# A change to a kernel

A Trainium2 kernel in raw Bass. Each change is traced through the code before it is run; then its result is given, and at the end why.

## The inputs

The reference program's inputs, by name, type and shape:

~~~text
x: float32 [16, 128, 128]
cond_1024: float32 [16, 128]
L0_cond_Wx: float32 [128, 512]
L0_cond_Wh: float32 [128, 512]
L0_cond_b: float32 [512]
L0_attn_W_theta: float32 [32, 128]
L0_attn_W_phi: float32 [32, 128]
L0_attn_W_g: float32 [128, 128]
L0_cond2_Wx: float32 [128, 512]
L0_cond2_Wh: float32 [128, 512]
L0_cond2_b: float32 [512]
L0_ffn_W1: float32 [128, 512]
L0_ffn_b1: float32 [512]
L0_ffn_W2: float32 [512, 128]
L0_ffn_b2: float32 [128]
~~~

## The kernel

This version passes the check below.

~~~python
import math
from contextlib import ExitStack
import concourse.bass as bass
from concourse import mybir
def build(nc, x, cond, l1_wx, l1_wh, l1_b, w_theta, w_phi, w_g,
          l2_wx, l2_wh, l2_b, f_w1, f_b1, f_w2, f_b2, out):
    f32 = mybir.dt.float32
    ALU = mybir.AluOpType
    ACT = mybir.ActivationFunctionType
    NB, T, D = x.shape
    H = D
    LAT = w_theta.shape[0]
    P = 128
    CH = P // NB
    NCH = T // CH
    ITER = NCH // 2
    STEPS = 2 * CH
    NJ = f_w1.shape[1] // P
    FILL = 2
    GI, GF, GO, GG = range(4)
    FIG = [GG, GF, GI]
    SC_OUT = 1.0 / math.sqrt(D) / 8.0
    ctx = ExitStack()
    with ctx:
        def sb(name, shape, dt=f32):
            return ctx.enter_context(nc.sbuf_tensor(name, shape, dt))
        def ps(name):
            return ctx.enter_context(nc.psum_tensor(name, [P, 512], f32))
        def sem(name):
            return ctx.enter_context(nc.semaphore(name))
        x_rows = sb("x_rows", [P, NCH, D])
        xT = sb("xT", [P, NCH + 1, P])
        x2T = sb("x2T", [P, NCH + 1, P])
        ident = sb("ident", [P, P])
        ones = sb("ones", [P, P])
        wx = [sb(f"wx{n}", [P, 4 * H]) for n in (1, 2)]
        wh = [sb(f"wh{n}", [P, 4 * H]) for n in (1, 2)]
        bias = [sb(f"bias{n}", [P, 4 * H]) for n in (1, 2)]
        cond_rows = sb("cond_rows", [NB, H])
        h0 = sb("h0", [P, NB])
        wtp = sb("wtp", [P, 2, D])
        wg_rows = sb("wg_rows", [P, D])
        proj = sb("proj", [P, 2, D])
        w1 = sb("w1", [P, NJ * P])
        w2 = sb("w2", [P, NJ, D])
        b1 = sb("b1", [P, NJ])
        b2 = sb("b2", [P, D])
        gates = sb("gates", [P, 2, 4 * NB])
        ogate = sb("ogate", [P, NB])
        prods = sb("prods", [P, 2 * NB])
        tanhc = sb("tanhc", [P, NB])
        ring = sb("ring", [P, STEPS, NB])
        hist = sb("hist", [P, NCH, P])
        hpg = sb("hpg", [P, 2, 2, 2 * D])
        pb = sb("pb", [P, NB, D])
        xin = sb("xin", [P, 2, P])
        xres = sb("xres", [P, 2, P])
        relu = sb("relu", [P, NJ, P])
        y_sb = sb("y_sb", [P, 2, D])
        fig = [ps("fig0"), ps("fig1")]
        ob = [ps("ob0"), ps("ob1")]
        bankU, bankV, bankY, bankW = ps("bankU"), ps("bankV"), ps("bankY"), ps("bankW")
        s_id = sem("s_id")
        s_w1l = sem("s_w1l")
        s_w2l = sem("s_w2l")
        s_x0 = sem("s_x0")
        s_xr = sem("s_xr")
        s_setA = sem("s_setA")
        s_setB = sem("s_setB")
        s_scale = sem("s_scale")
        s_tr = sem("s_tr")
        quad_done = sem("quad_done")
        h0_done = sem("h0_done")
        proj_done = sem("proj_done")
        fig_ready = [sem("fig_ready1"), sem("fig_ready2")]
        o_ready = [sem("o_ready1"), sem("o_ready2")]
        gates_done = [sem("gates_done1"), sem("gates_done2")]
        tanh_done = [sem("tanh_done1"), sem("tanh_done2")]
        prod_done = [sem("prod_done1"), sem("prod_done2")]
        c_ready = [sem("c_ready1"), sem("c_ready2")]
        h_ready = [sem("h_ready1"), sem("h_ready2")]
        hist_saved = [sem("hist_saved0"), sem("hist_saved1")]
        a_mm1 = sem("a_mm1")
        a_cp1 = sem("a_cp1")
        a_mm2 = sem("a_mm2")
        a_cp2 = sem("a_cp2")
        a_mm3 = sem("a_mm3")
        x2_done = sem("x2_done")
        xin_loaded = [sem("xin_loaded0"), sem("xin_loaded1")]
        xres_loaded = [sem("xres_loaded0"), sem("xres_loaded1")]
        xp_done = sem("xp_done")
        u_ready = sem("u_ready")
        relu_done = sem("relu_done")
        y_ready = sem("y_ready")
        y_copied = sem("y_copied")
        y_stored = [sem("y_stored0"), sem("y_stored1")]
        block = ctx.enter_context(nc.Block())
        def gate_cols(g):
            return slice(g * H, (g + 1) * H)
        x_tb = x.rearrange("b (c t) d -> t b c d", t=CH)
        out_tb = out.rearrange("b (c t) d -> c t b d", t=CH)
        @block.sync
        def _(sp):
            sp.dma_start(cond_rows[:], cond).then_inc(s_x0, 16)
            for t in range(CH):
                sp.dma_start(x_rows[NB * t:NB * t + NB, :, :], x_tb[t]).then_inc(s_xr, 16)
            sp.sem_inc(hist_saved[0], 16)
            sp.sem_inc(hist_saved[1], 16)
            with sp.Fori(0, ITER) as i:
                for half in range(2):
                    sp.wait_ge(h_ready[0], i * STEPS + (CH * (half + 1) + 1))
                    sp.dma_start(hist[:, bass.ds(i * 2 + half, 1), :],
                                 ring[:, CH * half:CH * half + CH, :].rearrange("p t b -> p (t b)").unsqueeze(1)
                                 ).then_inc(hist_saved[half], 16)
            sp.wait_ge(x2_done, NB)
            sp.dma_start(xin[:, 0, :], x2T[:, 0, :]).then_inc(xin_loaded[0], 16)
            sp.wait_ge(s_setB, 2)
            sp.dma_start(xres[:, 1, :], x2T[:, NCH, :]).then_inc(xres_loaded[1], 16)
            sp.sem_inc(y_stored[0], 16)
            sp.sem_inc(y_stored[1], 32)
            def bring(i, half):
                c = i * 2 + half
                if not (isinstance(c, int) and c == 0):
                    sp.wait_ge(y_ready, c)
                sp.dma_start(xres[:, half:half + 1, :], x2T[:, bass.ds(c, 1), :]).then_inc(xres_loaded[half], 16)
                if not (isinstance(c, int) and c == 0):
                    sp.wait_ge(xp_done, c)
                sp.dma_start(xin[:, 1 - half:2 - half, :], x2T[:, bass.ds(c + 1, 1), :]).then_inc(xin_loaded[1 - half], 16)
            def store(c, slot, count):
                sp.wait_ge(y_copied, count + 1)
                sp.dma_start(out_tb[c], y_sb[:, slot, :]).then_inc(y_stored[slot], 16)
            bring(0, 0)
            bring(0, 1)
            store(0, 0, 2)
            with sp.Fori(1, ITER) as i:
                bring(i, 0)
                c1 = sp.snap(i * 2 - 1)
                sp.wait_ge(y_copied, c1 + 3)
                sp.dma_start(out_tb[bass.ds(c1, 1)].rearrange("o t b d -> (o t) b d"), y_sb[:, 1, :]).then_inc(y_stored[1], 16)
                bring(i, 1)
                c2 = sp.snap(i * 2)
                sp.wait_ge(y_copied, c2 + 3)
                sp.dma_start(out_tb[bass.ds(c2, 1)].rearrange("o t b d -> (o t) b d"), y_sb[:, 0, :]).then_inc(y_stored[0], 16)
            store(NCH - 1, 1, NCH + 1)
            for slot in range(2):
                sp.wait_ge(y_stored[slot], 16 * (NCH // 2 + 1 + slot))
        @block.gpsimd
        def _(pool):
            nc.gpsimd.memset(ident[:], 0.0).then_inc(s_id, 1)
            pool.wait_ge(s_id, 1)
            nc.gpsimd.affine_select(out=ident[:], in_=ident[:], compare_op=ALU.not_equal, fill=1.0, base=0,
                                    pattern=[[-1, P]], channel_multiplier=1).then_inc(s_id, 1)
            nc.gpsimd.memset(bias[1][:], 0.0).then_inc(s_setA, 1)
            nc.gpsimd.memset(wtp[:], 0.0).then_inc(s_setA, 1)
            pool.wait_ge(s_setA, 2)
            pool.dma_start(bias[1][0:1, :], l2_b.unsqueeze(0)).then_inc(s_w2l, 16)
            pool.dma_start(wtp[0:LAT, 0, :], w_theta).then_inc(s_w2l, 16)
            pool.dma_start(wtp[0:LAT, 1, :], w_phi).then_inc(s_w2l, 16)
            pool.dma_start(wg_rows[:], w_g).then_inc(s_w2l, 16)
            pool.dma_start(wx[1][:], l2_wx).then_inc(s_w2l, 16)
            pool.dma_start(wh[1][:], l2_wh).then_inc(s_w2l, 16)
            pool.dma_start(w1[:], f_w1).then_inc(s_w2l, 16)
            pool.dma_start(w2[:], f_w2.rearrange("(j p) d -> p j d", p=P)).then_inc(s_w2l, 16)
            pool.dma_start(b1[:], f_b1.rearrange("(j p) -> p j", p=P), allow_slow_non_contiguous=True).then_inc(s_w2l, 16)
            pool.dma_start(b2[:], f_b2.unsqueeze(0).broadcast_to([P, D])).then_inc(s_w2l, 16)
            nc.gpsimd.memset(xT[:, NCH, :], 0.0).then_inc(s_setB, 1)
            nc.gpsimd.memset(x2T[:, NCH, :], 0.0).then_inc(s_setB, 1)
            pool.wait_ge(s_w2l, 160)
            for n, src in enumerate((wx[1], wh[1], bias[1])):
                by = 0.5 if n == 1 else 1.0
                nc.gpsimd.tensor_scalar(src[:, 0:3 * H], src[:, 0:3 * H], 0.5 * by, None, ALU.mult).then_inc(s_setB, 1)
                if n == 1:
                    nc.gpsimd.tensor_scalar(src[:, 3 * H:], src[:, 3 * H:], by, None, ALU.mult).then_inc(s_setB, 1)
            nc.gpsimd.tensor_scalar(w1[:], w1[:], 0.5, None, ALU.mult).then_inc(s_setB, 1)
        SETB = 2 + 4 + 1
        @block.tensor
        def _(pe):
            def project_gate(layer, p, g, rhs):
                if g == GO:
                    dst = ob[p][:, 0:P]
                    first = True
                else:
                    k = FIG.index(g)
                    dst = fig[p][:, 0:3 * P].rearrange("p (t g b) -> p t g b", g=3, b=NB)[:, :, k, :]
                    first = k == 0
                r = rhs.rearrange("p (t b) -> p t b", b=NB) if g != GO else rhs
                o = ones[:, :].rearrange("p (t b) -> p t b", b=NB) if g != GO else ones[:, :]
                nc.tensor.matmul(dst, wx[layer][:, gate_cols(g)], r, start=first, stop=False, skip_group_check=True)
                return nc.tensor.matmul(dst, bias[layer][:, gate_cols(g)], o, start=False, stop=False,
                                        skip_group_check=True)
            def step(layer, s, count):
                p, t = s // CH, s % CH
                prev = ring[:, (s - 1) % STEPS, :]
                pe.wait_ge(h_ready[layer], count)
                for k, g in enumerate(FIG):
                    c0 = (3 * t + k) * NB
                    last = nc.tensor.matmul(fig[p][:, c0:c0 + NB], wh[layer][:, gate_cols(g)], prev,
                                            start=False, stop=True, skip_group_check=True)
                last.then_inc(fig_ready[layer], 1)
                nc.tensor.matmul(ob[p][:, NB * t:NB * t + NB], wh[layer][:, gate_cols(GO)], prev,
                                 start=False, stop=True, skip_group_check=True).then_inc(o_ready[layer], 1)
            pe.wait_ge(s_id, 2)
            pe.wait_ge(s_x0, 16)
            nc.tensor.transpose(bankW[:, 0:NB], cond_rows[:], ident[0:NB, 0:NB]).then_inc(s_tr, 1)
            pe.wait_ge(s_xr, 16 * CH)
            for q in range(NCH // 4):
                bank = (bankU, bankV)[q % 2]
                if q >= 2:
                    pe.wait_ge(quad_done, q - 1)
                for c in range(4):
                    last = nc.tensor.transpose(bank[:, c * P:c * P + P], x_rows[:, 4 * q + c, :], ident[:])
                last.then_inc(s_tr, 1)
            pe.wait_ge(quad_done, 1)
            pe.wait_ge(s_scale, 6)
            for g in FIG + [GO]:
                project_gate(0, 0, g, xT[:, 0, :])
            pe.wait_ge(quad_done, NCH // 4)
            pe.wait_ge(h0_done, 1)
            pe.wait_ge(s_setB, 1)
            with pe.Fori(0, ITER) as i:
                for s in range(STEPS):
                    p, t = s // CH, s % CH
                    step(0, s, i * STEPS + (s + 1))
                    if t < 4:
                        g = (FIG + [GO])[t]
                        rhs = xT[:, bass.ds(i * 2 + (p + 1), 1), :].rearrange("p c n -> p (c n)")
                        project_gate(0, 1 - p, g, rhs)
                    else:
                        for _ in range(FILL):
                            nc.tensor.matmul(bankW[:, 0:P], ones[:], ident[:], start=True, stop=True)
            pe.wait_ge(s_w2l, 160)
            nc.tensor.matmul(bankU[:, 0:P], wtp[:, 1, :], wtp[:, 0, :], start=True, stop=True).then_inc(s_tr, 1)
            nc.tensor.transpose(bankV[:, 0:P], wg_rows[:], ident[:]).then_inc(s_tr, 1)
            pe.wait_ge(proj_done, 2)
            for half in range(2):
                pe.wait_ge(hist_saved[half], 16 * ITER + 16)
            hist_b = hist[:].rearrange("p c (t b) -> p b (c t)", b=NB)
            mm1 = [bankU, bankV]
            for pair in range(NB // 2):
                if pair >= 2:
                    pe.wait_ge(a_cp1, pair - 1)
                for k in range(2):
                    last = nc.tensor.matmul(mm1[pair % 2][:, 256 * k:256 * k + 256], hist_b[:, 2 * pair + k, :],
                                            proj[:].rearrange("p a n -> p (a n)"), start=True, stop=True)
                last.then_inc(a_mm1, 1)
                if pair >= 1:
                    q = pair - 1
                    pe.wait_ge(a_cp1, q + 1)
                    if q >= 2:
                        pe.wait_ge(a_cp2, q - 1)
                    for k in range(2):
                        last = nc.tensor.matmul((bankY, bankW)[q % 2][:, P * k:P * k + P], hpg[:, q % 2, k, 0:D],
                                                hpg[:, q % 2, k, D:2 * D], start=True, stop=True)
                    last.then_inc(a_mm2, 1)
            q = NB // 2 - 1
            pe.wait_ge(a_cp1, q + 1)
            pe.wait_ge(a_cp2, q - 1)
            for k in range(2):
                last = nc.tensor.matmul((bankY, bankW)[q % 2][:, P * k:P * k + P], hpg[:, q % 2, k, 0:D],
                                        hpg[:, q % 2, k, D:2 * D], start=True, stop=True)
            last.then_inc(a_mm2, 1)
            for b in range(NB):
                pe.wait_ge(a_cp2, b // 2 + 1)
                if b >= 2:
                    pe.wait_ge(x2_done, b - 1)
                nc.tensor.matmul((bankU, bankV)[b % 2][:, 0:P], pb[:, b, :], hist_b[:, b, :],
                                 start=True, stop=True).then_inc(a_mm3, 1)
            pe.wait_ge(s_setB, SETB)
            pe.wait_ge(xin_loaded[0], 16)
            for g in FIG + [GO]:
                last = project_gate(1, 0, g, xin[:, 0, :])
            last.then_inc(xp_done, 1)
            def ffn_up(half, j):
                return nc.tensor.matmul((bankU, bankV)[j // 2][:, P * (j % 2):P * (j % 2) + P],
                                        w1[:, j * P:j * P + P],
                                        ring[:, CH * half:CH * half + CH, :].rearrange("p t b -> p (t b)"),
                                        start=True, stop=True)
            def ffn_down(j):
                return nc.tensor.matmul(bankY[:, 0:D], relu[:, j, :], w2[:, j, :], start=False, stop=(j == NJ - 1))
            def residual(half):
                return nc.tensor.matmul(bankY[:, 0:D], xres[:, half, :], ident[:], start=True, stop=False)
            with pe.Fori(0, ITER) as i:
                for s in range(STEPS):
                    p, t = s // CH, s % CH
                    step(1, s, i * STEPS + (s + 1))
                    c = i * 2 + p
                    if t == 0:
                        for j in range(2):
                            last = ffn_up(1 - p, j)
                        last.then_inc(u_ready, 1)
                    if t == 1:
                        for j in range(2, 4):
                            last = ffn_up(1 - p, j)
                        last.then_inc(u_ready, 1)
                    if t == 2:
                        pe.wait_ge(xres_loaded[1 - p], i * 16 + 16)
                        pe.wait_ge(y_copied, c + 1)
                        residual(1 - p)
                    if t == 3:
                        pe.wait_ge(relu_done, c * 4 + 2)
                        ffn_down(0)
                        ffn_down(1)
                    if t == 4:
                        pe.wait_ge(relu_done, c * 4 + 4)
                        ffn_down(2)
                        ffn_down(3).then_inc(y_ready, 1)
                    if t == 5:
                        pe.wait_ge(xin_loaded[1 - p], i * 16 + 16 * (p + 1))
                        project_gate(1, 1 - p, FIG[0], xin[:, 1 - p, :])
                    if t == 6:
                        project_gate(1, 1 - p, FIG[1], xin[:, 1 - p, :])
                    if t == 7:
                        project_gate(1, 1 - p, FIG[2], xin[:, 1 - p, :])
                        project_gate(1, 1 - p, GO, xin[:, 1 - p, :]).then_inc(xp_done, 1)
            pe.wait_ge(h_ready[1], T + 1)
            for j in range(4):
                last = ffn_up(1, j)
                if j % 2:
                    last.then_inc(u_ready, 1)
            pe.wait_ge(xres_loaded[1], 16 * (ITER + 1))
            pe.wait_ge(y_copied, NCH + 1)
            residual(1)
            for j in range(4):
                if j % 2 == 0:
                    pe.wait_ge(relu_done, 4 * NCH + 2 + j)
                last = ffn_down(j)
            last.then_inc(y_ready, 1)
        @block.scalar
        def _(act):
            act.dma_start(wx[0][:], l1_wx).then_inc(s_w1l, 16)
            act.dma_start(wh[0][:], l1_wh).then_inc(s_w1l, 16)
            act.wait_ge(s_scale, 1)
            act.dma_start(bias[0][0:1, :], l1_b.unsqueeze(0)).then_inc(s_w1l, 16)
            act.wait_ge(s_id, 2)
            nc.scalar.activation(tanhc[:, 0:1], ident[:, 0:1], ACT.Tanh)
            act.wait_ge(s_tr, 1)
            nc.scalar.mul(h0[:], bankW[:, 0:NB], 2.0).then_inc(h0_done, 1)
            def step(layer, s, n):
                p, t = s // CH, s % CH
                n1 = n + 1
                act.wait_ge(fig_ready[layer], n1)
                nc.scalar.activation(gates[:, s % 2, NB:4 * NB], fig[p][:, 3 * NB * t:3 * NB * (t + 1)],
                                     ACT.Tanh).then_inc(gates_done[layer], 1)
                act.wait_ge(o_ready[layer], n1)
                nc.scalar.activation(ogate[:], ob[p][:, NB * t:NB * t + NB], ACT.Tanh).then_inc(tanh_done[layer], 1)
                act.wait_ge(c_ready[layer], n1)
                nc.scalar.activation(tanhc[:], gates[:, (s + 1) % 2, 0:NB], ACT.Tanh,
                                     scale=0.5).then_inc(tanh_done[layer], 1)
            with act.Fori(0, ITER) as i:
                for s in range(STEPS):
                    step(0, s, i * STEPS + s)
            act.wait_ge(s_tr, 2 + NCH // 4)
            nc.scalar.mul(proj[:, 0, :], bankU[:, 0:P], SC_OUT).then_inc(proj_done, 1)
            act.wait_ge(s_tr, 3 + NCH // 4)
            nc.scalar.copy(proj[:, 1, :], bankV[:, 0:P]).then_inc(proj_done, 1)
            for pair in range(NB // 2):
                act.wait_ge(a_mm1, pair + 1)
                if pair >= 2:
                    act.wait_ge(a_mm2, pair - 1)
                nc.scalar.copy(hpg[:, pair % 2, :, :].rearrange("p a n -> p (a n)"),
                               (bankU, bankV)[pair % 2][:, :]).then_inc(a_cp1, 1)
            with act.Fori(0, ITER) as i:
                for s in range(STEPS):
                    step(1, s, i * STEPS + s)
        @block.vector
        def _(dve):
            nc.vector.memset(bias[0][:], 0.0).then_inc(s_scale, 1)
            nc.vector.memset(ones[:], 1.0).then_inc(s_scale, 1)
            nc.vector.memset(gates[:, 0, 0:NB], 0.0)
            dve.wait_ge(s_w1l, 48)
            for n, src in enumerate((wx[0], wh[0], bias[0])):
                by = 0.5 if n == 1 else 1.0
                nc.vector.tensor_scalar(src[:, 0:3 * H], src[:, 0:3 * H], 0.5 * by, None, ALU.mult).then_inc(s_scale, 1)
                if n == 1:
                    nc.vector.tensor_scalar(src[:, 3 * H:], src[:, 3 * H:], by, None, ALU.mult).then_inc(s_scale, 1)
            dve.wait_ge(h0_done, 1)
            nc.vector.tensor_copy(ring[:, STEPS - 1, :], h0[:]).then_inc(h_ready[0], 1)
            for q in range(NCH // 4):
                dve.wait_ge(s_tr, 2 + q)
                nc.vector.tensor_copy(xT[:, 4 * q:4 * q + 4, :].rearrange("p c n -> p (c n)"),
                                      (bankU, bankV)[q % 2][:, :]).then_inc(quad_done, 1)
            def step(layer, s, n, extra_wait=None):
                p = s % 2
                n1 = n + 1
                dve.wait_ge(gates_done[layer], n1)
                nc.vector.scalar_tensor_tensor(out=prods[:], in0=gates[:, p, 2 * NB:4 * NB], scalar=1.0,
                                               in1=gates[:, p, 0:2 * NB], op0=ALU.add,
                                               op1=ALU.mult).then_inc(prod_done[layer], 1)
                dve.wait_ge(prod_done[layer], n1)
                nc.vector.scalar_tensor_tensor(out=gates[:, 1 - p, 0:NB], in0=prods[:, 0:NB], scalar=0.5,
                                               in1=prods[:, NB:2 * NB], op0=ALU.mult,
                                               op1=ALU.add).then_inc(c_ready[layer], 1)
                if extra_wait:
                    dve.wait_ge(*extra_wait)
                dve.wait_ge(tanh_done[layer], n * 2 + 2)
                nc.vector.scalar_tensor_tensor(out=ring[:, s, :], in0=ogate[:], scalar=1.0, in1=tanhc[:],
                                               op0=ALU.add, op1=ALU.mult).then_inc(h_ready[layer], 1)
            with dve.Fori(0, ITER) as i:
                for s in range(STEPS):
                    step(0, s, i * STEPS + s, (hist_saved[s // CH], i * 16 + 16) if s % CH == 0 else None)
            dve.wait_ge(hist_saved[1], 16 * ITER + 16)
            nc.vector.tensor_copy(ring[:, STEPS - 1, :], h0[:]).then_inc(h_ready[1], 1)
            nc.vector.memset(gates[:, 0, 0:NB], 0.0)
            for pair in range(NB // 2):
                dve.wait_ge(a_mm2, pair + 1)
                nc.vector.tensor_copy(pb[:, 2 * pair:2 * pair + 2, :].rearrange("p a n -> p (a n)"),
                                      (bankY, bankW)[pair % 2][:, 0:2 * P]).then_inc(a_cp2, 1)
            xb = xT[:, 0:NCH, :].rearrange("p c (t b) -> p b (c t)", b=NB)
            x2b = x2T[:, 0:NCH, :].rearrange("p c (t b) -> p b (c t)", b=NB)
            for b in range(NB):
                dve.wait_ge(a_mm3, b + 1)
                nc.vector.tensor_tensor(out=x2b[:, b, :], in0=(bankU, bankV)[b % 2][:, 0:P], in1=xb[:, b, :],
                                        op=ALU.add).then_inc(x2_done, 1)
            dve.wait_ge(s_setB, SETB)
            dve.sem_inc(y_copied, 1)
            def relu_block(j):
                nc.vector.tensor_scalar(relu[:, j, :], (bankU, bankV)[j // 2][:, P * (j % 2):P * (j % 2) + P],
                                        b1[:, j:j + 1], 0.0, ALU.add, ALU.max).then_inc(relu_done, 1)
            with dve.Fori(0, ITER) as i:
                for s in range(STEPS):
                    p, t = s // CH, s % CH
                    step(1, s, i * STEPS + s)
                    c = i * 2 + p
                    if t == 0:
                        dve.wait_ge(u_ready, c * 2 + 1)
                        relu_block(0)
                    if t == 1:
                        relu_block(1)
                        dve.wait_ge(u_ready, c * 2 + 2)
                        relu_block(2)
                    if t == 2:
                        relu_block(3)
                    if t == 5:
                        dve.wait_ge(y_stored[1 - p], i * 16 + 16)
                        dve.wait_ge(y_ready, c + 1)
                        nc.vector.tensor_tensor(out=y_sb[:, 1 - p, :], in0=bankY[:, 0:D], in1=b2[:],
                                                op=ALU.add).then_inc(y_copied, 1)
            for j in range(4):
                if j % 2 == 0:
                    dve.wait_ge(u_ready, 2 * NCH + 1 + j // 2)
                relu_block(j)
            dve.wait_ge(y_stored[1], 16 * ITER + 16)
            dve.wait_ge(y_ready, NCH + 1)
            nc.vector.tensor_tensor(out=y_sb[:, 1, :], in0=bankY[:, 0:D], in1=b2[:], op=ALU.add).then_inc(y_copied, 1)
_INS = ['x', 'cond_1024', 'L0_cond_Wx', 'L0_cond_Wh', 'L0_cond_b', 'L0_attn_W_theta', 'L0_attn_W_phi', 'L0_attn_W_g',
        'L0_cond2_Wx', 'L0_cond2_Wh', 'L0_cond2_b', 'L0_ffn_W1', 'L0_ffn_b1', 'L0_ffn_W2', 'L0_ffn_b2']
def kernel(**inputs):
    import numpy as _np
    import concourse.bacc as _bacc
    from concourse import mybir as _mybir
    from concourse.bass_utils import run_bass_kernel_spmd as _run
    nc = _bacc.Bacc("TRN2", target_bir_lowering=False, num_devices=1)
    arrays, args = {}, []
    for name in _INS:
        a = _np.ascontiguousarray(inputs[name])
        arrays[f"in_{name}_dram"] = a
        args.append(nc.dram_tensor(f"in_{name}_dram", a.shape, _mybir.dt.from_np(a.dtype), kind="ExternalInput").ap())
    x = inputs['x']
    out = nc.dram_tensor("out_0_dram", tuple(x.shape), _mybir.dt.float32, kind="ExternalOutput").ap()
    build(nc, *args, out)
    r = _run(nc, [arrays], core_ids=[0])
    return r.results[0]["out_0_dram"]
~~~

## The check

Each version is built for the chip and then run in the instruction-level simulator with its race detector on. The run must end, and the outputs must be finite and agree with the reference within bounds. A version can fail by a data race, a semaphore race, a deadlock, NaN or inf, wrong values, a read of memory that it has not written, or a refusal by the build. The simulator fills memory that was never written with NaN and refuses most reads of bytes that still belong to an earlier tile.

## Change 1, to the kernel above

~~~diff
--- before.py
+++ after.py
@@ -5,6 +5,8 @@
 def build(nc, x, cond, l1_wx, l1_wh, l1_b, w_theta, w_phi, w_g,
           l2_wx, l2_wh, l2_b, f_w1, f_b1, f_w2, f_b2, out):
     f32 = mybir.dt.float32
+    bf16 = mybir.dt.bfloat16
+    f16 = mybir.dt.float16
     ALU = mybir.AluOpType
     ACT = mybir.ActivationFunctionType
     NB, T, D = x.shape
@@ -19,7 +21,9 @@
     FILL = 2
     GI, GF, GO, GG = range(4)
     FIG = [GG, GF, GI]
-    SC_OUT = 1.0 / math.sqrt(D) / 8.0
+    HS = 2.0 ** 14
+    H_UNIT = 2.0 * HS
+    SC_OUT = 1.0 / math.sqrt(D)
     ctx = ExitStack()
     with ctx:
         def sb(name, shape, dt=f32):
@@ -38,6 +42,8 @@
         bias = [sb(f"bias{n}", [P, 4 * H]) for n in (1, 2)]
         cond_rows = sb("cond_rows", [NB, H])
         h0 = sb("h0", [P, NB])
+        wh_parts = [sb(f"wh_parts{n}", [P, 3, 4 * H], bf16) for n in (1, 2)]
+        wh_rest = [sb(f"wh_rest{n}", [P, 4 * H]) for n in (1, 2)]
         wtp = sb("wtp", [P, 2, D])
         wg_rows = sb("wg_rows", [P, D])
         proj = sb("proj", [P, 2, D])
@@ -47,6 +53,9 @@
         b2 = sb("b2", [P, D])
         gates = sb("gates", [P, 2, 4 * NB])
         ogate = sb("ogate", [P, NB])
+        ogate1 = sb("ogate1", [P, NB])
+        h_hi = sb("h_hi", [P, STEPS, NB], f16)
+        h_lo = sb("h_lo", [P, STEPS, NB], f16)
         prods = sb("prods", [P, 2 * NB])
         tanhc = sb("tanhc", [P, NB])
         ring = sb("ring", [P, STEPS, NB])
@@ -79,6 +88,10 @@
         prod_done = [sem("prod_done1"), sem("prod_done2")]
         c_ready = [sem("c_ready1"), sem("c_ready2")]
         h_ready = [sem("h_ready1"), sem("h_ready2")]
+        hi_ready = [sem("hi_ready1"), sem("hi_ready2")]
+        lo_ready = [sem("lo_ready1"), sem("lo_ready2")]
+        o1_done = [sem("o1_done1"), sem("o1_done2")]
+        s_part = [sem("s_part1"), sem("s_part2")]
         hist_saved = [sem("hist_saved0"), sem("hist_saved1")]
         a_mm1 = sem("a_mm1")
         a_cp1 = sem("a_cp1")
@@ -99,6 +112,22 @@
             return slice(g * H, (g + 1) * H)
         x_tb = x.rearrange("b (c t) d -> t b c d", t=CH)
         out_tb = out.rearrange("b (c t) d -> c t b d", t=CH)
+        def split_wh(eng, e, layer):
+            done, w, parts, rest = s_part[layer], wh[layer], wh_parts[layer], wh_rest[layer]
+            for k in range(3):
+                src = w if k == 0 else rest
+                e.tensor_copy(parts[:, k, :], src[:]).then_inc(done, 1)
+                eng.wait_ge(done, 2 * k + 1)
+                if k < 2:
+                    e.tensor_tensor(out=rest[:], in0=src[:], in1=parts[:, k, :], op=ALU.subtract).then_inc(done, 1)
+                    eng.wait_ge(done, 2 * k + 2)
+        def start_h(dve, layer):
+            last = STEPS - 1
+            nc.vector.tensor_copy(h_hi[:, last, :], h0[:]).then_inc(hi_ready[layer], 1)
+            nc.vector.tensor_copy(ring[:, last, :], h0[:]).then_inc(h_ready[layer], 1)
+            dve.wait_ge(hi_ready[layer], 1)
+            nc.vector.tensor_tensor(out=h_lo[:, last, :], in0=h0[:], in1=h_hi[:, last, :],
+                                    op=ALU.subtract).then_inc(lo_ready[layer], 1)
         @block.sync
         def _(sp):
             sp.dma_start(cond_rows[:], cond).then_inc(s_x0, 16)
@@ -144,6 +173,7 @@
             store(NCH - 1, 1, NCH + 1)
             for slot in range(2):
                 sp.wait_ge(y_stored[slot], 16 * (NCH // 2 + 1 + slot))
+        SETB = 2 + 4 + 1
         @block.gpsimd
         def _(pool):
             nc.gpsimd.memset(ident[:], 0.0).then_inc(s_id, 1)
@@ -167,12 +197,13 @@
             nc.gpsimd.memset(x2T[:, NCH, :], 0.0).then_inc(s_setB, 1)
             pool.wait_ge(s_w2l, 160)
             for n, src in enumerate((wx[1], wh[1], bias[1])):
-                by = 0.5 if n == 1 else 1.0
+                by = 1.0 / H_UNIT if n == 1 else 1.0
                 nc.gpsimd.tensor_scalar(src[:, 0:3 * H], src[:, 0:3 * H], 0.5 * by, None, ALU.mult).then_inc(s_setB, 1)
                 if n == 1:
                     nc.gpsimd.tensor_scalar(src[:, 3 * H:], src[:, 3 * H:], by, None, ALU.mult).then_inc(s_setB, 1)
-            nc.gpsimd.tensor_scalar(w1[:], w1[:], 0.5, None, ALU.mult).then_inc(s_setB, 1)
-        SETB = 2 + 4 + 1
+            nc.gpsimd.tensor_scalar(w1[:], w1[:], 1.0 / H_UNIT, None, ALU.mult).then_inc(s_setB, 1)
+            pool.wait_ge(s_setB, SETB)
+            split_wh(pool, nc.gpsimd, 1)
         @block.tensor
         def _(pe):
             def project_gate(layer, p, g, rhs):
@@ -190,15 +221,23 @@
                                         skip_group_check=True)
             def step(layer, s, count):
                 p, t = s // CH, s % CH
-                prev = ring[:, (s - 1) % STEPS, :]
-                pe.wait_ge(h_ready[layer], count)
-                for k, g in enumerate(FIG):
-                    c0 = (3 * t + k) * NB
-                    last = nc.tensor.matmul(fig[p][:, c0:c0 + NB], wh[layer][:, gate_cols(g)], prev,
-                                            start=False, stop=True, skip_group_check=True)
-                last.then_inc(fig_ready[layer], 1)
-                nc.tensor.matmul(ob[p][:, NB * t:NB * t + NB], wh[layer][:, gate_cols(GO)], prev,
-                                 start=False, stop=True, skip_group_check=True).then_inc(o_ready[layer], 1)
+                def passes(h, gs):
+                    for g in gs:
+                        if g == GO:
+                            dst = ob[p][:, NB * t:NB * t + NB]
+                        else:
+                            c0 = (3 * t + FIG.index(g)) * NB
+                            dst = fig[p][:, c0:c0 + NB]
+                        for part in range(3):
+                            last = nc.tensor.matmul(dst, wh_parts[layer][:, part, gate_cols(g)],
+                                                    h[:, (s - 1) % STEPS, :],
+                                                    start=False, stop=True, skip_group_check=True)
+                    return last
+                pe.wait_ge(hi_ready[layer], count)
+                passes(h_hi, FIG + [GO])
+                pe.wait_ge(lo_ready[layer], count)
+                passes(h_lo, FIG).then_inc(fig_ready[layer], 1)
+                passes(h_lo, [GO]).then_inc(o_ready[layer], 1)
             pe.wait_ge(s_id, 2)
             pe.wait_ge(s_x0, 16)
             nc.tensor.transpose(bankW[:, 0:NB], cond_rows[:], ident[0:NB, 0:NB]).then_inc(s_tr, 1)
@@ -215,6 +254,7 @@
             for g in FIG + [GO]:
                 project_gate(0, 0, g, xT[:, 0, :])
             pe.wait_ge(quad_done, NCH // 4)
+            pe.wait_ge(s_part[0], 5)
             pe.wait_ge(h0_done, 1)
             pe.wait_ge(s_setB, 1)
             with pe.Fori(0, ITER) as i:
@@ -266,6 +306,7 @@
                 nc.tensor.matmul((bankU, bankV)[b % 2][:, 0:P], pb[:, b, :], hist_b[:, b, :],
                                  start=True, stop=True).then_inc(a_mm3, 1)
             pe.wait_ge(s_setB, SETB)
+            pe.wait_ge(s_part[1], 5)
             pe.wait_ge(xin_loaded[0], 16)
             for g in FIG + [GO]:
                 last = project_gate(1, 0, g, xin[:, 0, :])
@@ -334,7 +375,7 @@
             act.wait_ge(s_id, 2)
             nc.scalar.activation(tanhc[:, 0:1], ident[:, 0:1], ACT.Tanh)
             act.wait_ge(s_tr, 1)
-            nc.scalar.mul(h0[:], bankW[:, 0:NB], 2.0).then_inc(h0_done, 1)
+            nc.scalar.mul(h0[:], bankW[:, 0:NB], H_UNIT).then_inc(h0_done, 1)
             def step(layer, s, n):
                 p, t = s // CH, s % CH
                 n1 = n + 1
@@ -350,9 +391,9 @@
                 for s in range(STEPS):
                     step(0, s, i * STEPS + s)
             act.wait_ge(s_tr, 2 + NCH // 4)
-            nc.scalar.mul(proj[:, 0, :], bankU[:, 0:P], SC_OUT).then_inc(proj_done, 1)
+            nc.scalar.mul(proj[:, 0, :], bankU[:, 0:P], SC_OUT / H_UNIT ** 2).then_inc(proj_done, 1)
             act.wait_ge(s_tr, 3 + NCH // 4)
-            nc.scalar.copy(proj[:, 1, :], bankV[:, 0:P]).then_inc(proj_done, 1)
+            nc.scalar.mul(proj[:, 1, :], bankV[:, 0:P], 1.0 / H_UNIT).then_inc(proj_done, 1)
             for pair in range(NB // 2):
                 act.wait_ge(a_mm1, pair + 1)
                 if pair >= 2:
@@ -369,12 +410,14 @@
             nc.vector.memset(gates[:, 0, 0:NB], 0.0)
             dve.wait_ge(s_w1l, 48)
             for n, src in enumerate((wx[0], wh[0], bias[0])):
-                by = 0.5 if n == 1 else 1.0
+                by = 1.0 / H_UNIT if n == 1 else 1.0
                 nc.vector.tensor_scalar(src[:, 0:3 * H], src[:, 0:3 * H], 0.5 * by, None, ALU.mult).then_inc(s_scale, 1)
                 if n == 1:
                     nc.vector.tensor_scalar(src[:, 3 * H:], src[:, 3 * H:], by, None, ALU.mult).then_inc(s_scale, 1)
+            dve.wait_ge(s_scale, 6)
+            split_wh(dve, nc.vector, 0)
             dve.wait_ge(h0_done, 1)
-            nc.vector.tensor_copy(ring[:, STEPS - 1, :], h0[:]).then_inc(h_ready[0], 1)
+            start_h(dve, 0)
             for q in range(NCH // 4):
                 dve.wait_ge(s_tr, 2 + q)
                 nc.vector.tensor_copy(xT[:, 4 * q:4 * q + 4, :].rearrange("p c n -> p (c n)"),
@@ -392,14 +435,22 @@
                                                op1=ALU.add).then_inc(c_ready[layer], 1)
                 if extra_wait:
                     dve.wait_ge(*extra_wait)
+                dve.wait_ge(tanh_done[layer], n * 2 + 1)
+                nc.vector.tensor_scalar(ogate1[:], ogate[:], 1.0, HS, ALU.add, ALU.mult).then_inc(o1_done[layer], 1)
+                dve.wait_ge(o1_done[layer], n1)
                 dve.wait_ge(tanh_done[layer], n * 2 + 2)
-                nc.vector.scalar_tensor_tensor(out=ring[:, s, :], in0=ogate[:], scalar=1.0, in1=tanhc[:],
-                                               op0=ALU.add, op1=ALU.mult).then_inc(h_ready[layer], 1)
+                nc.vector.tensor_tensor(out=h_hi[:, s, :], in0=ogate1[:], in1=tanhc[:],
+                                        op=ALU.mult).then_inc(hi_ready[layer], 1)
+                nc.vector.tensor_tensor(out=ring[:, s, :], in0=ogate1[:], in1=tanhc[:],
+                                        op=ALU.mult).then_inc(h_ready[layer], 1)
+                dve.wait_ge(h_ready[layer], n1 + 1)
+                nc.vector.tensor_tensor(out=h_lo[:, s, :], in0=ring[:, s, :], in1=h_hi[:, s, :],
+                                        op=ALU.subtract).then_inc(lo_ready[layer], 1)
             with dve.Fori(0, ITER) as i:
                 for s in range(STEPS):
                     step(0, s, i * STEPS + s, (hist_saved[s // CH], i * 16 + 16) if s % CH == 0 else None)
             dve.wait_ge(hist_saved[1], 16 * ITER + 16)
-            nc.vector.tensor_copy(ring[:, STEPS - 1, :], h0[:]).then_inc(h_ready[1], 1)
+            start_h(dve, 1)
             nc.vector.memset(gates[:, 0, 0:NB], 0.0)
             for pair in range(NB // 2):
                 dve.wait_ge(a_mm2, pair + 1)
~~~

### Trace

1. The diff, hunk by hunk.
- Constants: `bf16`, `f16`, `HS = 2^14`, `H_UNIT = 2^15`, and a new `SC_OUT`.
- Buffers: `wh_parts`, `wh_rest`, `ogate1`, `h_hi`, `h_lo`.
- Semaphores: `hi_ready`, `lo_ready`, `o1_done`, `s_part`, two of each.
- Helpers: `split_wh`, `start_h`; `SETB` moves up.
- Pool: new scales on `wh[1]` and `w1`, then `split_wh(pool, nc.gpsimd, 1)`.
- PE: `step` makes 24 matmuls from `wh_parts` and `h_hi`/`h_lo` into `fig[p]`, `ob[p]`; two `s_part` waits.
- ACT: `h0` and `proj` scales.
- DVE: `wh[0]` scale, split, `start_h`, and a new tail of `step`.

2. Are scales consistent? `ogate1 = (o+1)*2^14`, and `ring = ogate1*tanhc`. Since `o+1` is 2·sigmoid, `ring` is 2^15·h, which is `H_UNIT`·h. `wh` and `w1` carry `1/H_UNIT`. In attention the first projection carries s/H², the second 1/H; hist enters three times, giving H³, so the result carries s. The old form gave 2³·s/8 = s. These agree.

3. Does `split_wh` count correctly? k=0: copy gives 1, wait 1, subtract gives 2, wait 2. k=1: 3, wait 3, 4, wait 4. k=2: 5, wait 5. PE waits for 5. Before it, Pool waits for `s_setB` 7: two memsets, one `wx`, two `wh`, one bias, one `w1`, total 7. DVE waits for `s_scale` 6: two memsets plus four scalings. All parts are therefore written before PE reads them, and `rest` before each read of it.

4. Startup order. `start_h(dve, 0)` follows `h0_done`, which needs only `s_tr` 1 and earlier ACT work. ACT's bias load needs `s_scale` 1, which DVE gives before its `s_w1l` wait. PE needs `quad_done`, which DVE gives afterwards without needing PE's new wait. No cycle exists.

5. Step n=0, layer 0. PE waits for `hi_ready` 1 and `lo_ready` 1, both from `start_h`, and reads slot 15. DVE waits for `gates_done` 1, `prod_done` 1, `tanh_done` 1, `o1_done` 1, `tanh_done` 2, then writes `h_hi`, `ring`, waits for `h_ready` 2 (start plus this step), and writes `h_lo`. PE's second step waits for 2 and 2. At n=15 the count waited for by PE is 16; at n=16 it is 17, reading slot 15 again. At n=T-1 DVE waits for `h_ready` T+1, which PE's tail also uses. Counts match.

6. Could `tanh_done >= 2n+1` be met by a different increment? ACT issues ogate then tanhc each step in a strict FIFO, as the Trainium skill's tensor-engine page states for that engine, and both increments sit on engine instructions. The first is always ogate's. Waiting for it needs `o_ready`, given by PE without needing this DVE step. No race and no cycle.

7. Is anything overwritten too early? `ogate` is read only by the `ogate1` instruction, whose `o1_done` is awaited; ACT rewrites it after `o_ready`, hence after PE saw `lo_ready`. `tanhc` is read by the `h_hi` and `ring` products; `h_ready` is awaited before `h_lo`. `h_lo` reads `h_hi` behind the intervening `ring` instruction plus that wait. Slot s of `h_hi` is rewritten 16 steps later, long after PE's read fed back through `fig_ready`.

8. PSUM banks. PE now writes `fig[p]` and `ob[p]` from `hi_ready`. `h_hi` follows `tanh_done` 2n+2, so ACT has finished reading both banks for the previous step. ACT reads `fig[p]` after `fig_ready` while PE is in `ob[p]`, a different bank. Only the projection uses `start=True`; the six passes per column add where the bits are set. `skip_group_check=True` stays on them.

9. PE's `h_ready` wait is gone; who covers `ffn_up`, which reads `ring`? In a step, `lo_ready` follows an explicit `h_ready` wait. In `start_h` the `ring` copy precedes the `h_lo` subtract on DVE's FIFO with no wait on the copy itself, and `lo_ready` comes from the later instruction. DVE's strict FIFO and its drain between operations put the copy first. The first `ffn_up(1, …)` result only feeds the discarded y, as `store(0, 0, 2)` starts at the second one. The SP hist loads still wait on `h_ready[0]`.

10. Operand legality. `h_hi`, `h_lo` are fp16 and `wh_parts` bf16, both two-byte types at aligned addresses in SBUF; outputs are fp32 in PSUM. The Trainium skill does not say that a bf16 stationary operand with an fp16 moving one is refused. Pool's copies and subtracts touch SBUF only. Elementwise writes to fp16 are not accumulations. Growth is 6 KiB for parts, 4 KiB for rest, and about 1 KiB for the rest.

11. Range of fp16. A step gives |ring| at most 2·2^14 = 32768, below 65504. `h_lo` is at most about half a unit in the last place of `h_hi`, near 8, well above subnormals. The start differs: `h0 = cond * 32768`, and `tensor_copy(h_hi[:, last, :], h0[:])` overflows if any |cond| reaches about 2. Then `h_hi` is inf, `h_lo` the opposite inf, and PSUM takes NaN. The values of `cond` are not in the printed lines, so this stays conditional.

12. Precision: three bf16 parts cover about 24 bits of weight, and fp16 hi plus lo cover about 22 bits of h, all summed in fp32. Errors should be of near-fp32 size.

13. Weighing. Counts, buffers, banks and scales close. The riskiest access is the copy of `h0` into fp16, safe only if the condition vector stays under 2; next is PE's use of `ring` behind `lo_ready`, closed by `dve.wait_ge(h_ready[layer], n1 + 1)` in steps. A mixed bf16/fp16 refusal is a small risk. A pass is forecast narrowly, with NaN from `h0` as the main alternative.

Verdict before the run: it passes the check (chance of passing: 60 in 100).

### Result

The version produced NaN or inf.

~~~text
NonfiniteError: h_hi has 80 nonfinite elements, 3.90625%
~~~

## Trying a fix

Step 11 found it. The 80 nonfinite elements are 3.90625% of 2048, one `h_hi` slot of `[P, NB]`, likely slot `STEPS - 1` from `start_h`. `HS = 2.0 ** 14` sets it off; a smaller unit is needed, and every scale follows `HS`.

~~~diff
--- before.py
+++ after.py
@@ -22,5 +22,5 @@
     GI, GF, GO, GG = range(4)
     FIG = [GG, GF, GI]
-    HS = 2.0 ** 14
+    HS = 2.0 ** 11
     H_UNIT = 2.0 * HS
     SC_OUT = 1.0 / math.sqrt(D)
~~~

`H_UNIT` becomes 2^12, so the fp16 copy of `h0` stays finite for |cond| below about 16, and a step gives at most 4096. All factors of `H_UNIT` in the scales are powers of two and follow `HS`. The small parts in `h_lo` move nearer the subnormals, yet even a flush below 2^-14 costs only 2^-26 in h. A refusal or race hidden behind the NaN, such as the bf16 and fp16 operands together, remains the main risk, and it is modest. Chance of passing: 86 in 100.

The patched version failed with a data race.

~~~text
RaceCondition: Single-core race (core 0)
WRITE(h_hi) without proper synchronization with prior op READ(h_hi) which is DVE instruction #787, but this WRITE is only synchronized with DVE instructions through #786.
Prior Instruction I-2077 : DVE TensorTensor wait:S[h_ready1]>=R[DVE_tmp_2074] out=[dt.float16@h_lo_set+240:[[256, 128], [1, 16]]] in=[dt.float32@ring_set+240:[[256, 128], [1, 16]], dt.float16@h_hi_set+240:[[256, 128], [1, 16]]] op=AluOpType.subtract  update:S[lo_ready1]++1
Current Instruction I-2081 : DVE TensorCopy wait:S[hist_saved1]>=144 out=[dt.float16@h_hi_set+240:[[256, 128], [1, 16]]] in=[dt.float32@h0_set:[[16, 128], [1, 16]]]  update:S[hi_ready2]++1
~~~

### A second try, on top of the first

The NaN is gone, so the scale was the first fault; a race it hid now shows. In the prior instruction, I-2077 and DVE #787, the last layer-0 `step` reads slot 15 of `h_hi` (offset 240 is 15*16) for its `h_lo` subtract. In the current one, I-2081, `start_h(dve, 1)` overwrites that slot. It waits only for `hist_saved1`, whose chain comes from the `ring` product's `h_ready` increment, #786. The change put the subtract after that product, with its own `lo_ready` increment that DVE never awaits. The `ring` and `h_lo` writes of the same `start_h` carry the same slip. The repair must prove the subtract complete before all three writes: `start_h` gives 1 and the steps give T, so `lo_ready[0]` reaches T + 1. One wait before the call covers them.

~~~diff
--- before.py
+++ after.py
@@ -451,4 +451,5 @@
                     step(0, s, i * STEPS + s, (hist_saved[s // CH], i * 16 + 16) if s % CH == 0 else None)
             dve.wait_ge(hist_saved[1], 16 * ITER + 16)
+            dve.wait_ge(lo_ready[0], T + 1)
             start_h(dve, 1)
             nc.vector.memset(gates[:, 0, 0:NB], 0.0)
~~~

The wait orders the last subtract before the rewrites of `h_hi`, `ring` and `h_lo`. Its count is exact, 1 + T, and the subtract depends on nothing after the wait, so no deadlock arises. Inside the steps, reuse sixteen steps later is ordered through PE and ACT, and `lo_ready[1]` also covers the `ring` copy that `ffn_up` reads. What remains is an unseen fault in layer 2 or a bound on the values; both look unlikely. Chance of passing: 88 in 100.

The patched version passed the check.

The run confirms both mends together: no nonfinite value and no race is left. It was not run on a chip. The patch cures both faults, but the first only for |cond| below about 16, since the fp16 copy of `h0` still has no bound of its own. It gives up some range at the small end of `h_lo` and makes DVE wait once between the layers. The second try was wrong to say that the `h_lo` write of `start_h` carries the same slip. That write waits for `hi_ready[layer]`, an increment of the `h_hi` copy, which comes after the last subtract on DVE, so it was already ordered. Only the `h_hi` and `ring` writes lacked the wait.

## Why change 1 failed

The first rule is the arithmetic of the format: the largest finite fp16 value is 65504, so 32768 · cond rounds to inf once |cond| is about 2. In the first kernel `h0` was 2 · cond and stayed fp32.

The second rule is the one that the race message applies: an engine's write needs a wait or an explicit drain that covers every earlier read of the same bytes, on the same engine too. A wait on a compute instruction's increment covers that instruction and the compute instructions before it on its engine, and none after it.

Before the change the product that wrote `ring` was the last DVE instruction to touch the slot that the second start rewrites. The wait for `hist_saved[1]` covered it. The change put a later reader behind that product.

A chip would likely be harmed too by the first fault, as the value does not fit the format. It was not run on one.

The trace in hindsight. Step 11 reached the first cause: "Then `h_hi` is inf". It then left the matter open because "The values of `cond` are not in the printed lines", and step 13 put it below a pass. That assumed the input stays under 2.

The printed code held the opposing evidence. No line clamps `cond` between its DMA, the transpose and the multiply by `H_UNIT`. The step's own bound for later states came from sigmoid and tanh, which the initial state never passes. With 2048 values, a margin of only 2 is thin for an ordinary unit-scale input.

Step 7 missed the second fault. It followed the reuse of `h_hi` only inside the loops, "16 steps later", where the path through PE and ACT orders it. The write by `start_h(dve, 1)` comes right after the last step of layer 0, with no such path. Step 5 counted `lo_ready` only for PE's waits.

Step 9 has a weak reason. It lets DVE's FIFO and drain put the `ring` copy first for PE. The Trainium skill's VectorE page calls that drain a start-to-start gap, not a data-visibility fence. The patched version keeps this place and passes, so the check accepts the later increment of `lo_ready` there; the drain still proves nothing.

To carry over. When a change scales a value up and stores it in fp16, bound every writer of that buffer separately. A starting state from a raw input lacks the bound that the recurrent steps get from sigmoid and tanh. When a change adds a reader at the end of a step, check each rewrite after the loop against that reader, on the same engine too.
